# A change to a kernel

A Trainium2 kernel in raw Bass. Each change is traced through the code before it is run; then its result is given, and at the end why.

## The inputs

The reference program's inputs, by name, type and shape:

~~~text
x: float32 [16, 64, 512]
ctx_4096: float32 [16, 64, 512]
pos_BxS2: int32 [16, 64]
mask_BxSxS2_ik0: int32 [16, 64, 64]
L0_xattn_Wq: float32 [64, 64]
L0_xattn_bq: float32 [64]
L0_xattn_Wk: float32 [64, 64]
L0_xattn_bk: float32 [64]
L0_xattn_Wv: float32 [64, 64]
L0_xattn_bv: float32 [64]
L0_xattn_Wo: float32 [64, 64]
L0_xattn_bo: float32 [64]
L0_ffn_Wg: float32 [1376, 512]
L0_ffn_Wu: float32 [1376, 512]
L0_ffn_Wd: float32 [512, 1376]
L0_ffn_ag: float32 [1376]
L0_ffn_au: float32 [1376]
L0_ffn_ad: float32 [512]
L1_xattn_Wq: float32 [512, 4096]
L1_xattn_Wk: float32 [512, 1024]
L1_xattn_Wv: float32 [512, 1024]
L1_xattn_Wo: float32 [4096, 512]
L1_ffn_gate_w: float32 [512, 8]
L1_ffn_expert_w: float32 [8, 512, 512]
~~~

## The kernel

This version passes the check below. Parts that the changes do not touch are left out, as marked.

~~~python
from contextlib import ExitStack
import concourse.bass as bass
import numpy as np
from concourse import mybir
F32 = mybir.dt.float32
F32R = mybir.dt.float32r
I32 = mybir.dt.int32
U32 = mybir.dt.uint32
ALU = mybir.AluOpType
ACT = mybir.ActivationFunctionType
AX_X = mybir.AxisListType.X
P = 128
BATCH, SEQ, E = 16, 64, 512
TT = BATCH * SEQ // P
EC = E // P
EPS = 1e-5
WARM_UP = 7
WH, WD, WIN = 8, 8, 16
BLK = 16
KEYS = 2 * BLK
PAD = WIN // 2
UNIT_T = 128
UNITS_PER_TILE = E // UNIT_T
# ... lines 24 to 26 left out
GRP = HEADS // KVH
QC = GRP * HD
KVC = 2 * HD
MAX_POS, THETA = 512, 10000.0
MASKED = -1e9
EXPERTS = 8
# ... lines 33 to 40 stand in the diff
    c[:, C_ID:C_HM] = np.eye(P)
    c[:, C_HM:C_HH] = (p[:, None] % SEQ) // WD == np.arange(WH)
    c[:, C_HH:C_BAND] = (p[:, None] % (SEQ // 2)) // WD == np.arange(WH // 2)
    j, t = np.arange(KEYS), p % BLK
    inside = (j[None] >= t[:, None]) & (j[None] < t[:, None] + WIN)
    c[:, C_BAND:C_IOTA] = np.where(inside, 0.0, -1e30)
    e = np.arange(EXPERTS)
    c[:, C_IOTA:C_BASE] = e
# ... lines 49 to 55 stand in the diff
def rotary_table():
    inv = (1.0 / np.float32(THETA) ** (np.arange(0, HD, 2, dtype=np.float32) / np.float32(HD))).astype(np.float32)
    f = np.arange(MAX_POS, dtype=np.float32)[:, None] * inv[None]
    return np.concatenate([np.cos(f), np.cos(f), np.sin(f), -np.sin(f)], -1).astype(np.float32)
def live(n, total):
    return not isinstance(n, int) or 0 <= n < total
# ... lines 62 to 76 left out
def views(room, *sizes):
    ends = np.cumsum(sizes).tolist()
    return [room[:, end - size:end] for end, size in zip(ends, sizes)]
def allocator(nc, stack):
    def sb(name, shape, dt=F32):
        return stack.enter_context(nc.sbuf_tensor(name, shape, dt))
    def sem(name):
        return stack.enter_context(nc.semaphore(name))
    return sb, sem
def norm_stats(nc, vec, src, tiles, stats, mv, veps, sem_stats, sem_aggr, sem_veps, loaded=None):
# ... lines 87 to 95 left out
    nc.vector.tensor_scalar(veps[:, some], mv[:, some, 1], EPS, None, ALU.add).then_inc(sem_veps, 1)
class NormedRows:
# ... lines 98 to 101 left out
    def __init__(self, nc, sh, st, name, rows):
        sem = allocator(nc, st)[1]
        self.nc, self.sh = nc, sh
        self.stats, self.mv, self.veps, self.std, self.rstd, self.spare = sh.norm_buffers
        self.rows = rows
        (self.counted, self.aggregated, self.eps_added, self.rooted, self.inverted, self.normed, self.transposed,
         self.high_done, self.low_done) = (sem(name + x) for x in
# ... lines 109 to 122 left out
    def aggregate(self, vec, t, slot):
        one = slice(slot, slot + 1)
        self.nc.vector.bn_aggr(self.mv[:, slot, :], self.stats[:, slot, :]).then_inc(self.aggregated, 1)
        vec.wait_ge(self.aggregated, t + 1)
        self.nc.vector.tensor_scalar(self.veps[:, one], self.mv[:, one, 1], EPS, None, ALU.add).then_inc(self.eps_added, 1)
    def root(self, act, t, slot):
        one = slice(slot, slot + 1)
        act.wait_ge(self.eps_added, t + 1)
        self.nc.scalar.activation(self.std[:, one], self.veps[:, one], ACT.Sqrt).then_inc(self.rooted, 1)
    def normalise(self, vec, t, slot):
        one = slice(slot, slot + 1)
        vec.wait_ge(self.rooted, t + 1)
        self.nc.vector.reciprocal(self.rstd[:, one], self.std[:, one]).then_inc(self.inverted, 1)
        vec.wait_ge(self.inverted, t + 1)
        self.nc.vector.tensor_scalar(self.row(t, slot).unsqueeze(1), self.sh.X[:, bass.ds(t, 1), :], self.mv[:, one, 0],
                                     self.rstd[:, one], ALU.subtract, ALU.mult).then_inc(self.normed, 1)
# ... lines 139 to 146 left out
    def high(self, act, t, bank):
        act.wait_ge(self.transposed, t + 3)
        self.nc.scalar.activation(self.sh.NTh[:, :, t * P:(t + 1) * P], bank.rearrange("p (c n) -> p c n", c=EC),
                                  ACT.Copy).then_inc(self.high_done, 1)
# ... lines 151 to 184 left out
def window_attention(nc, sh, d, norm, ffn):
# ... lines 186 to 189 left out
    with ExitStack() as st:
        sb, sem = allocator(nc, st)
# ... lines 192 to 211 left out
        blank = sb("wa_blank", [P, E])
# ... lines 213 to 219 left out
        x_loaded, ctx_loaded = ([part for a, b in LOADS for part in [sem(f"wa_{x}{a}")] * (b - a)] for x in ("x", "ctx"))
# ... lines 221 to 223 left out
        S = {x: sem("wa_" + x) for x in names}
        with nc.Block() as block:
            @block.sync
            def _(sp):
                def load(dst, name, done, a, b):
                    sp.dma_start(dst[:, a:b, :], d[name][2 * a:2 * b, :, :].rearrange("(t b) s e -> (b s) t e", b=2)
                                 ).then_inc(done[a], 16)
                load(sh.X, "x", x_loaded, *LOADS[0])
                sp.dma_start(sh.const[:], d["consts"][:, :C_BASE]).then_inc(S["const_loaded"], 16)
# ... lines 233 to 235 left out
                load(sh.CTX, "ctx", ctx_loaded, *LOADS[0])
                load(sh.X, "x", x_loaded, *LOADS[1])
                load(sh.CTX, "ctx", ctx_loaded, *LOADS[1])
                sp.wait_ge(S["zeroed"], 2)
                sp.wait_ge(S["const_loaded"], 16)
                for e in range(EXPERTS):
                    sp.dma_start(d["slots"][e * CAP:(e + 1) * CAP, :].rearrange("(a p) e -> p a e", p=P),
                                 blank[:].unsqueeze(1).broadcast_to([P, CAP // P, E])).then_inc(S["const_loaded"], 16)
                ffn.first_loads(sp)
                sp.wait_ge(S["const_loaded"], 16 + 16 * EXPERTS)
            @block.tensor
            def _(pe):
                pe.wait_ge(S["zeroed"], 1)
                for _ in range(WARM_UP):
                    nc.tensor.matmul(PJ, wT[:, 0, :], wT[:].rearrange("p a b -> p (a b)"), start=True, stop=True)
                pe.wait_ge(S["const_loaded"], 16)
                pe.wait_ge(S["loaded"], 128)
                for b2 in range(2):
# ... lines 254 to 259 left out
                def project_context(t, which, done):
                    ctx = sh.CTX[:, bass.ds(t, 1), :].rearrange("p a e -> p (a e)")
                    nc.tensor.matmul(PJ, wT[:, which, :], ctx, start=True, stop=True).then_inc(done, 1)
                def step(n, u, t):
                    q = u % 4
                    if live(t + 1, TT):
                        if q == 0:
                            if not isinstance(t, int) or t >= 0:
                                pe.wait_ge(S["v_ready"], t + 1)
                            if not isinstance(t, int) or t >= 2:
                                pe.wait_ge(norm.low_done, t - 1)
# ... lines 271 to 279 left out
                    if q == 3 and live(t - 2, TT - 1):
                        if live(t + 1, TT):
                            pe.wait_ge(S["v_ready"], t + 2)
                        else:
                            pe.wait_ge(norm.low_done, t - 1)
# ... lines 285 to 310 left out
                    if live(n, UNITS):
                        for g in range(2):
                            for i in range(4):
                                for b2 in range(2):
                                    rows = slice(b2 * SEQ, (b2 + 1) * SEQ)
# ... lines 316 to 338 left out
                    if live(m, UNITS):
                        for g in range(2):
                            for quarter in range(4):
                                for i in range(4):
                                    rows = slice(i * KEYS, (i + 1) * KEYS)
# ... lines 344 to 352 left out
            def _(vec):
                def statistics(k, tiles):
# ... lines 355 to 357 left out
                    nc.vector.reciprocal(rstd[:, some], std[:, some]).then_inc(S["rstd"], 1)
                    vec.wait_ge(S["rstd"], k)
                statistics(1, range(FIRST))
                vec.wait_ge(S["const_loaded"], 16)
# ... lines 362 to 367 left out
                def normalise(t, slot):
                    if not isinstance(t, int) or t >= 2:
                        vec.wait_ge(S["q_mm"], t - 1)
                    one = bass.ds(t, 1)
                    nc.vector.tensor_scalar(xn[:, slot:slot + 1, :], sh.X[:, one, :], mv[:, one, 0], rstd[:, one],
                                            ALU.subtract, ALU.mult).then_inc(S["normed"], 1)
                def add_bias(t, which, mm, dst, ready):
                    vec.wait_ge(S[mm], t + 1)
                    nc.vector.tensor_scalar(dst, PJ, bias[:, which:which + 1], None, ALU.add).then_inc(S[ready], 1)
# ... lines 377 to 379 left out
                def step(n, u, t):
# ... lines 381 to 387 left out
                    if live(m, UNITS):
                        vec.wait_ge(S["banded"], m + 1)
                        nc.vector.reduce_max(mx[:, w, :], sm[:, w, :, :], AX_X).then_inc(S["maxed"], 1)
# ... lines 391 to 403 left out
                    if q == 1 and live(t - 2, TT - 1):
                        norm.count(vec, t - 2, slot)
                        norm.await_count(vec, t - 2)
# ... lines 407 to 412 left out
                    if live(m, UNITS):
                        vec.wait_ge(S["exped"], m + 1)
                        nc.vector.reduce_sum(su[:, w, :], sm[:, w, :, :], AX_X).then_inc(S["summed"], 1)
                        vec.wait_ge(S["summed"], m + 1)
                        nc.vector.reciprocal(rc[:, w, :], su[:, w, :]).then_inc(S["recip"], 1)
# ... lines 418 to 433 left out
                    if live(m, UNITS):
# ... lines 435 to 437 left out
                        nc.vector.scalar_tensor_tensor(x, AO.rearrange("p (a e) -> p a e", a=1), bias[:, 3:4], x,
                                                       ALU.add, ALU.add).then_inc(S["x_added"], 1)
                    m = n - 4
                    if live(m, UNITS):
# ... lines 442 to 445 left out
                        for h in range(HH):
                            part = OH[:, :, h * 2 * BLK:(h + 1) * 2 * BLK]
                            if h == 0:
                                nc.vector.tensor_scalar(own, part, hh4[:, h:h + 1], None, ALU.mult).then_inc(S["selected"], 1)
                            else:
                                vec.wait_ge(S["selected"], (HH - 1) * m + h)
                                nc.vector.scalar_tensor_tensor(own, part, hh4[:, h:h + 1], own, ALU.mult,
                                                               ALU.add).then_inc(S["selected" if h < HH - 1 else "oh_copied"], 1)
# ... lines 454 to 460 left out
            def _(gp):
                nc.gpsimd.memset(wT[:], 0.0).then_inc(S["zeroed"], 1)
                nc.gpsimd.memset(blank[:], 0.0).then_inc(S["zeroed"], 1)
                nc.gpsimd.memset(ffn.agu, 0.0).then_inc(ffn.agu_zeroed, 1)
                for padded in (kp, vp):
                    nc.gpsimd.memset(padded[:, :, 0:PAD], 0.0).then_inc(S["padded"], 1)
                    nc.gpsimd.memset(padded[:, :, PAD + E:], 0.0).then_inc(S["padded"], 1)
                norm.give_credits(gp)
                gp.wait_ge(S["const_loaded"], 16)
                def step(n, u, t):
# ... lines 471 to 477 left out
                    if live(m, UNITS):
                        gp.wait_ge(S["recip"], m + 1)
                        s = sm[:, w, :, :]
                        nc.gpsimd.tensor_tensor(s, s, rc[:, w, :].unsqueeze(2).broadcast_to([P, 16, KEYS]),
                                                ALU.mult).then_inc(S["probs"], 1)
                    if live(n, UNITS):
                        gp.wait_ge(S["keyed"], n + 1)
                        s = sm[:, u % 4, :, :]
                        nc.gpsimd.tensor_tensor(s, s, band.unsqueeze(1).broadcast_to([P, 16, KEYS]),
                                                ALU.add).then_inc(S["banded"], 1)
                pipeline(gp, step, *STEPS)
            @block.scalar
            def _(act):
# ... lines 491 to 495 left out
                act.wait_ge(S["const_loaded"], 16)
                def step(n, u, t):
# ... lines 498 to 502 left out
                    if live(m, UNITS):
# ... lines 504 to 506 left out
                        nc.scalar.activation(vt[:, (u - 3) % 2, :, :].rearrange("p g x -> p (g x)"), VT,
                                             ACT.Copy).then_inc(S["vt_copied"], 1)
# ... lines 509 to 524 left out
                    if isinstance(n, int) and c < TT:
                        act.wait_ge(S["ct_tr"], c + 1)
                        nc.scalar.activation(sh.CTh[:, :, c * P:(c + 1) * P], CT[c % 2].rearrange("p (c n) -> p c n", c=EC),
                                             ACT.Copy).then_inc(S["ct_hi"], 1)
# ... lines 529 to 532 left out
class GatedInputs:
    SIZE = 7 * E + 2 * IT
    def __init__(self, nc, st, room, d):
        sem = allocator(nc, st)[1]
# ... lines 537 to 543 left out
    def load(self, sp, i, slot):
        w, done = width(i), self.loaded[slot]
        rows = bass.ds(i * P, w)
# ... lines 547 to 561 left out
def gated_ffn(nc, sh, d, norm, ffn, next_norm, cross, spent):
    HALF = TT * P // 2
    STEPS = (0, 4, 10, IT + 2, 2, 2)
    with ExitStack() as st:
        sb, sem = allocator(nc, st)
# ... lines 567 to 577 left out
        T = [sh.PS[:, 0, :], sh.PS[:, 1, :]]
        G, U = sh.PS[:, 2, :], sh.PS[:, 3, :]
        D = sh.PS[:, 4:8, :]
        names = ("columns d_scaled g_tr u_tr d_tr g_hi u_hi d_hi g_split u_split d_split "
                 "g_mm u_mm silu gated h_hi h_split d_mm added").split()
        S = {x: sem("ff_" + x) for x in names}
# ... lines 584 to 807 left out
class CrossInputs:
    SPLITS = {10: (0, 1), 11: (2,), 12: (3,)}
    def __init__(self, nc, sh, st, d):
        sb, sem = allocator(nc, st)
        self.nc, self.sh, self.d = nc, sh, d
        self.raw = sb("ca_raw", [P, 2, QC])
# ... lines 814 to 884 left out
def cross_attention(nc, sh, d, norm, next_norm, cross):
# ... lines 886 to 889 left out
    with ExitStack() as st:
        sb, sem = allocator(nc, st)
        ident = sh.const[:, C_ID:C_HM]
        raw, kvraw, wq, cap, cosT, sinT = cross.raw, cross.kvraw, cross.wq, cross.cap, cross.cosT, cross.sinT
# ... lines 894 to 911 left out
        S = {x: sem("ca_" + x) for x in names}
# ... lines 913 to 923 left out
        with nc.Block() as block:
            @block.sync
            def _(sp):
# ... lines 927 to 938 left out
                for p in range(EC):
                    sp.wait_ge(S["w_split"], 8 * KVH - 1 + p)
                    sp.dma_start(raw[:, p % 2, :], d["experts"][0, p * P:(p + 1) * P, :]).then_inc(cross.raw_loaded[p % 2], 16)
# ... lines 942 to 952 left out
            def _(pe):
                def step(n, u, g):
                    past = not isinstance(n, int)
                    t, j = u % TT, u % 2
                    if live(n, UNITS):
# ... lines 958 to 969 left out
                        if not past and j == 0 and n < TT:
                            pe.wait_ge(norm.low_done, n + 3)
# ... lines 972 to 980 left out
                    rows, tiles, banks = rows_due(n)
# ... lines 982 to 1019 left out
                    if live(m, UNITS):
# ... lines 1021 to 1023 left out
                        for b2 in range(2):
                            rows = slice(b2 * SEQ, (b2 + 1) * SEQ)
# ... lines 1026 to 1030 left out
            def _(act):
# ... lines 1032 to 1038 left out
                def step(n, u, g):
                    past = not isinstance(n, int)
                    rows, tiles, banks = rows_due(n)
# ... lines 1042 to 1055 left out
                    if live(n, UNITS):
# ... lines 1057 to 1062 left out
                        nc.scalar.activation(V[:, u % 4, :], KV[:, HD:], ACT.Copy).then_inc(S["kv_copied"], 1)
                    m = n - 3
                    if live(m, UNITS):
# ... lines 1066 to 1068 left out
                        nc.scalar.activation(pT, PP, ACT.Copy).then_inc(S["pp_copied"], 1)
# ... lines 1070 to 1091 left out
            def _(vec):
                norm.await_credits(vec)
# ... lines 1094 to 1096 left out
                def step(n, u, g):
                    past = not isinstance(n, int)
                    t, j = u % TT, u % 2
                    rows, tiles, banks = rows_due(n)
                    if tiles:
                        if n == UNITS:
                            rows.await_credits(vec)
# ... lines 1104 to 1108 left out
                    if live(m, UNITS):
                        vec.wait_ge(S["exped"], m + 1)
                        nc.vector.reduce_sum(su[:, w, :], sm[:, w, :, :], AX_X).then_inc(S["summed"], 1)
                        vec.wait_ge(S["summed"], m + 1)
                        nc.vector.reciprocal(rc[:, w, :], su[:, w, :]).then_inc(S["recip"], 1)
# ... lines 1114 to 1122 left out
                    if live(m, UNITS):
                        vec.wait_ge(S["o_mm"], m + 1)
                        x = sh.X[:, (t - 5) % TT, :]
                        nc.vector.tensor_tensor(x, x, O, ALU.add).then_inc(S["added"], 1)
# ... lines 1127 to 1143 left out
                    if live(m, UNITS):
# ... lines 1145 to 1148 left out
                        nc.vector.scalar_tensor_tensor(
                            s.rearrange("p (h b) k -> p h (b k)", h=2), SC.rearrange("p (h k) -> p h k", h=2), HD ** -0.5,
                            cap[:, (t - 2) % TT, :].unsqueeze(1).broadcast_to([P, 2, P]),
                            ALU.mult, ALU.min).then_inc(S["capped"], 1)
                        vec.wait_ge(S["capped"], m + 1)
                        nc.vector.reduce_max(mx[:, w, :], s, AX_X).then_inc(S["maxed"], 1)
# ... lines 1155 to 1158 left out
            def _(gp):
# ... lines 1160 to 1175 left out
                def step(n, u, g):
# ... lines 1177 to 1179 left out
                    if live(m, UNITS):
                        gp.wait_ge(S["recip"], m + 1)
                        s = sm[:, w, :, :]
                        nc.gpsimd.tensor_tensor(s, s, rc[:, w, :].unsqueeze(2).broadcast_to([P, 4, SEQ]),
                                                ALU.mult).then_inc(S["probs"], 1)
                    if past or n != 0:
                        weights_low(n, u, g)
                    if live(n, UNITS):
# ... lines 1188 to 1191 left out
                        if not past and n == 2:
                            gp.wait_ge(norm.transposed, TT + 2)
                        parts = [x[:, 0:2 * PAIR].rearrange("p (m b q) -> p m b q", m=2, b=4) for x in (xc, xs)]
                        last = nc.gpsimd.tensor_tensor(qT[:, slot, j, :, :].rearrange("p b (m q) -> p m b q", m=2),
                                                       *parts, ALU.add)
                        if j == 1:
                            last = nc.gpsimd.tensor_tensor(kT[:, slot, :], xc[:, 2 * PAIR:], xs[:, 2 * PAIR:], ALU.add)
                        last.then_inc(S["roped"], 1)
                    m, w = n - 2, u % 2
                    if live(m, UNITS):
                        gp.wait_ge(S["maxed"], m + 1)
                        s = sm[:, w, :, :]
                        nc.gpsimd.tensor_tensor(s, s, mx[:, w, :].unsqueeze(2).broadcast_to([P, 4, SEQ]),
# ... lines 1205 to 1208 left out
                for p in range(EC):
                    gp.wait_ge(S["kv_hi"], p + 1)
                    low(split_source(p - EC, p - EC + 2 * TT, 0)[0]).then_inc(S["kv_split"], 1)
                first_wo_low(range(2))
                pipeline(gp, step, 0, *STEPS[1:])
# ... lines 1214 to 1226 stand in the diff
        xr, yr = (x.rearrange("p (a e) -> p a e", e=E) for x in views(sh.room, XR * E, YR * E))
        lg = sb("rf_lg", [P, TT, EXPERTS])
        top = sb("rf_top", [P, TT, EXPERTS])
        at = sb("rf_at", [P, TT, EXPERTS], U32)
        atf = sb("rf_atf", [P, TT, 2])
        pick = sb("rf_pick", [P, TT, 2, EXPERTS])
        both = sb("rf_both", [P, TT, EXPERTS])
        sofar = sb("rf_sofar", [P, EXPERTS])
        rank = sb("rf_rank", [P, TT, EXPERTS])
# ... lines 1236 to 1242 stand in the diff
        over = sb("rf_over", [P, EXPERTS, EXPERTS])
        tiles_of, ends = sb("rf_tiles_of", [P, EXPERTS]), sb("rf_ends", [P, EXPERTS])
        upsum = sb("rf_upsum", [P, EXPERTS, EXPERTS])
        passed = sb("rf_passed", [P, SLOT_TILES, EXPERTS - 1])
        before = sb("rf_before", [P, SLOT_TILES, EXPERTS - 1])
        expert, ahead, row = (sb("rf_" + x, [P, SLOT_TILES]) for x in ("expert", "ahead", "row"))
        in_ring = sb("rf_in_ring", [P, SLOT_TILES])
        plan_f = sb("rf_plan_f", [P, 3, SLOT_TILES])
        plan = sb("rf_plan", [P, 3, SLOT_TILES], I32)
        free_f = sb("rf_free_f", [P, EXPERTS])
        free_at = sb("rf_free_at", [P, EXPERTS], I32)
        T = [sh.PS[:, 0, :], sh.PS[:, 1, :]]
        LG, RK = ([sh.PS[:, first + step, 0:TT * EXPERTS].rearrange("p (t e) -> p t e", e=EXPERTS) for step in (0, 2)]
                  for first in (2, 3))
        TOTAL = sh.PS[:, 6, 0:EXPERTS]
# ... lines 1258 to 1264 stand in the diff
        S = {x: sem("rf_" + x) for x in names}
        with nc.Block() as block:
            @block.sync
            def _(sp):
                sp.dma_start(table[:], d["consts"][:, C_BASE:C_END]).then_inc(S["table_loaded"], 16)
                for k in range(EC, CHUNKS):
                    if k >= EC + RAW:
                        sp.wait_ge(S["w_split"], k - RAW + 1)
# ... lines 1273 to 1279 stand in the diff
            def place(e):
                return e % RING
            def raw_turn(k):
                return 16 * ((k - EC) // RAW + 1)
            @block.tensor
            def _(pe):
                def logits(tiles):
                    for t in tiles:
# ... lines 1288 to 1292 left out
                def ranks(tiles):
                    some = slice(tiles[0], tiles[-1] + 1)
                    pe.wait_ge(S["merged"], some.stop if tiles is EARLY else TT + 1)
                    nc.tensor.matmul(RK[tiles is LATE][:, some, :], tri, both[:, some, :], start=True, stop=False)
                    if tiles is LATE:
                        nc.tensor.matmul(RK[tiles is LATE][:, some, :], one, sofar[:].unsqueeze(1).broadcast_to([P, len(tiles), EXPERTS]),
# ... lines 1299 to 1308 left out
                pe.wait_ge(norm.low_done, TT + 1)
# ... lines 1310 to 1314 left out
                def turn(j):
                    pe.wait_ge(row_loaded[j % XR], 16 * (j // XR + 1))
# ... lines 1317 to 1321 left out
                pe.wait_ge(S["planned"], 1)
                turn(0)
                for j in range(SLOT_TILES):
# ... lines 1325 to 1329 left out
                    if j >= 4:
                        pe.wait_ge(S["y_copied"], j - 3)
                    pe.wait_ge(S["w_split"], need)
                    place_of = slice(j % TT * P, (j % TT + 1) * P)
                    for c in range(EC):
                        hi, lo = (W[:, bass.ds(at_ring, 1), part, c, :].rearrange("p a n -> p (a n)") for part in range(2))
                        last = mm3(nc, D[:, j % 4, :], sh.NTh[:, c, place_of], sh.NTl[:, c, place_of], hi, lo,
                                   c == 0, c == EC - 1)
                    last.then_inc(S["d_mm"], 1)
            @block.scalar
            def _(act):
                def expert_high(e):
                    for p in range(EC):
                        k = e * EC + p
                        act.wait_ge(raw_loaded[k % RAW], raw_turn(k))
                        nc.scalar.activation(W[:, place(e), 0, p, :], raw[:, k % RAW, :], ACT.Copy).then_inc(S["w_hi"], 1)
                def fetch(j):
                    act.wait_ge(S["planned"], 1)
                    if j >= XR:
                        act.wait_ge(S["x_tr"], j - XR + 1)
# ... lines 1350 to 1355 stand in the diff
                    norm.root(act, t, t % 2)
                for t in LATE:
                    norm.high(act, t, T[t % 2])
                for e in (1, 2, 3):
                    expert_high(e)
                act.wait_ge(S["weighed"], 1)
                nc.scalar.activation(e2[:], e2[:], ACT.Exp).then_inc(S["weighed"], 1)
                act.wait_ge(S["scattered"], 32 * TT)
                for j in range(XR):
                    fetch(j)
                for j in range(SLOT_TILES):
                    act.wait_ge(S["x_tr"], j + 1)
                    if j >= TT:
                        act.wait_ge(S["d_mm"], j - TT + 2)
                    nc.scalar.activation(sh.NTh[:, :, j % TT * P:(j % TT + 1) * P], T[j % 2].rearrange("p (c n) -> p c n", c=EC),
# ... lines 1371 to 1379 stand in the diff
                def expert_low(e):
                    for p in range(EC):
                        k = e * EC + p
                        gp.wait_ge(S["w_hi"], k - EC + 1)
                        nc.gpsimd.tensor_tensor(W[:, place(e), 1, p, :], raw[:, k % RAW, :], W[:, place(e), 0, p, :].bitcast(F32),
                                                ALU.subtract).then_inc(S["w_split"], 1)
                def scatter(tiles):
                    gp.wait_ge(S["slot_ready"], 1 if tiles is EARLY else 2)
                    for t in tiles:
                        for k in range(2):
                            gp.indirect_dma_start(d["slots"], bass.IndirectOffsetOnAxis(ap=slot[:, t, k:k + 1], axis=0),
                                                  norm.rows[t], None).then_inc(S["scattered"], 16)
                nc.gpsimd.memset(spare[:, 0:1], 0.0).then_inc(S["w_split"], EC)
                nc.gpsimd.memset(spare[:, 1:2], 0.0).then_inc(S["d_mm"], 1)
# ... lines 1394 to 1398 left out
                for e in range(RING, EXPERTS):
                    gp.wait_ge(S["planned"], 1)
                    done = gp.value_load(free_at[0:1, e - RING:e - RING + 1], min_val=1, max_val=SLOT_TILES + 1)
                    gp.wait_ge(S["d_mm"], done)
                    gp.sem_inc(S["planned"])
                    for p in range(EC):
                        k = e * EC + p
# ... lines 1406 to 1421 stand in the diff
                    some = slice(tiles[0], tiles[-1] + 1)
                    n = len(tiles)
                    vec.wait_ge(S["lg_mm"], some.stop)
                    nc.vector.tensor_copy(lg[:, some, :], LG[tiles is LATE][:, some, :]).then_inc(S["chain"], 1)
                    vec.wait_ge(S["chain"], counted + 1)
# ... lines 1427 to 1432 left out
                    nc.vector.tensor_copy(atf[:, some, :], at[:, some, 0:2]).then_inc(S["chain"], 1)
                    vec.wait_ge(S["chain"], counted + 2)
                    nc.vector.tensor_tensor(pick[:, some], iota.unsqueeze(1).unsqueeze(1).broadcast_to([P, n, 2, EXPERTS]),
                                            atf[:, some, :].unsqueeze(3).broadcast_to([P, n, 2, EXPERTS]),
                                            ALU.is_equal).then_inc(S["chain"], 1)
                    vec.wait_ge(S["chain"], counted + 3)
                    nc.vector.tensor_tensor(both[:, some, :], pick[:, some, 0, :], pick[:, some, 1, :], ALU.add
                                            ).then_inc(S["merged"], n)
                def give_slots(tiles, counted, turn):
# ... lines 1442 to 1444 left out
                    nc.vector.tensor_tensor(rank[:, some, :], RK[tiles is LATE][:, some, :], base.unsqueeze(1).broadcast_to([P, n, EXPERTS]),
                                            ALU.add).then_inc(S["chain"], 1)
# ... lines 1447 to 1451 left out
                    nc.vector.reduce_sum(slotf[:, some, :], placed[:, some], AX_X).then_inc(S["chain"], 1)
                    vec.wait_ge(S["chain"], counted + 3)
                    nc.vector.tensor_copy(slot[:, some, :], slotf[:, some, :]).then_inc(S["slot_ready"], 1)
# ... lines 1455 to 1458 left out
                nc.vector.reduce_sum(sofar[:], both[:, 0:TT - 2, :].rearrange("p t e -> p e t"), AX_X).then_inc(S["merged"], 1)
# ... lines 1460 to 1464 left out
                nc.vector.tensor_tensor(e2[:], top[:, :, 1], top[:, :, 0], ALU.subtract).then_inc(S["weighed"], 1)
# ... lines 1466 to 1470 left out
                nc.vector.tensor_tensor(over[:], tall(TOTAL, EXPERTS), wide(step_row, EXPERTS), ALU.is_gt).then_inc(S["chain"], 1)
                vec.wait_ge(S["chain"], 13)
                nc.vector.reduce_sum(tiles_of[:], over[:], AX_X).then_inc(S["chain"], 1)
                vec.wait_ge(S["chain"], 14)
                nc.vector.tensor_tensor(upsum[:], upto, wide(tiles_of[:], EXPERTS), ALU.mult).then_inc(S["chain"], 1)
                vec.wait_ge(S["chain"], 15)
                nc.vector.reduce_sum(ends[:], upsum[:], AX_X).then_inc(S["chain"], 1)
# ... lines 1478 to 1480 left out
                nc.vector.tensor_scalar(free_f[:], ends[:], 1.0, None, ALU.add).then_inc(S["chain"], 1)
                vec.wait_ge(S["chain"], 18)
                nc.vector.tensor_tensor(before[:], passed[:], wide(tiles_of[:, 0:EXPERTS - 1], SLOT_TILES), ALU.mult
                                        ).then_inc(S["chain"], 1)
                nc.vector.reduce_sum(expert[:], passed[:], AX_X).then_inc(S["chain"], 1)
                nc.vector.tensor_copy(free_at[:], free_f[:]).then_inc(S["chain"], 1)
                vec.wait_ge(S["chain"], 21)
                nc.vector.reduce_sum(ahead[:], before[:], AX_X).then_inc(S["chain"], 1)
                nc.vector.tensor_scalar(in_ring[:], expert[:], float(RING), -float(RING), ALU.is_ge, ALU.mult).then_inc(S["chain"], 1)
                nc.vector.tensor_scalar(plan_f[:, 1, :], expert[:], float(EC), float(EC), ALU.mult, ALU.add).then_inc(S["chain"], 1)
                vec.wait_ge(S["chain"], 24)
                nc.vector.tensor_tensor(plan_f[:, 0, :], expert[:], in_ring[:], ALU.add).then_inc(S["chain"], 1)
                nc.vector.tensor_tensor(row[:], tile_no, ahead[:], ALU.subtract).then_inc(S["chain"], 1)
                vec.wait_ge(S["chain"], 26)
                nc.vector.tensor_scalar(row[:], row[:], float(P), None, ALU.mult).then_inc(S["chain"], 1)
                vec.wait_ge(S["chain"], 27)
                nc.vector.scalar_tensor_tensor(plan_f[:, 2, :], expert[:], float(CAP), row[:], ALU.mult, ALU.add
                                               ).then_inc(S["chain"], 1)
                vec.wait_ge(S["chain"], 28)
                nc.vector.tensor_scalar(plan_f[:, 2, :], plan_f[:, 2, :], float(EXPERTS * CAP - P), None, ALU.min
                                        ).then_inc(S["chain"], 1)
# ... lines 1502 to 1549 stand in the diff
        sh = Shared()
        sh.X = st.enter_context(nc.sbuf_tensor("X", [P, TT, E], F32))
        sh.const = st.enter_context(nc.sbuf_tensor("const", [P, C_BASE], F32))
        sh.PS = st.enter_context(nc.psum_tensor("PS", [P, 8, 512], F32))
        sh.NTh, sh.NTl, sh.CTh, sh.CTl = (
            st.enter_context(nc.sbuf_tensor(x, [P, EC, TT * P], F32R)) for x in ("NTh", "NTl", "CTh", "CTl"))
        d["slots"], d["outs"] = (nc.dram_tensor(x, (rows, E), F32).ap()
                                 for x, rows in (("slots", EXPERTS * CAP), ("outs", SLOT_TILES * P)))
        sh.norm_buffers = NormedRows.buffers(allocator(nc, st)[0])
        sh.qT = st.enter_context(nc.sbuf_tensor("qT", [P, 4 * E], F32))
        norm1, norm2 = (NormedRows(nc, sh, st, name, views(sh.qT, E, E, E, E)[2:]) for name in ("n1", "n2"))
        sh.room = st.enter_context(nc.sbuf_tensor("room", [P, GatedInputs.SIZE], F32))
        ffn = GatedInputs(nc, st, sh.room, d)
        with nc.sbuf_tensor("CTX", [P, TT, E], F32) as sh.CTX:
            spent = window_attention(nc, sh, d, norm1, ffn)
        sh.W = st.enter_context(nc.sbuf_tensor("W", [P, RING, 2, EC, E], F32R))
        cross = CrossInputs(nc, sh, st, d)
        q_rows = views(sh.qT, E, E, E, E)
        norm3 = NormedRows(nc, sh, st, "n3", q_rows[:2] + views(cross.cosT, E, E) + views(cross.sinT, E, E) + q_rows[2:])
# ... lines 1569 to 1593 left out
~~~

## The check

Each version is built for the chip and then run in the instruction-level simulator with its race detector on. The run must end, and the outputs must be finite and agree with the reference within bounds. A version can fail by a data race, a semaphore race, a deadlock, NaN or inf, wrong values, a read of memory that it has not written, or a refusal by the build. The simulator fills memory that was never written with NaN and refuses most reads of bytes that still belong to an earlier tile.

## Change 1, to the kernel above

~~~diff
--- before.py
+++ after.py
@@ -33,8 +33,9 @@
 CAP = BATCH * SEQ
 SLOT_TILES = 2 * CAP // P + EXPERTS - 1
 RING = 4
-(C_ID, C_HM, C_HH, C_BAND, C_IOTA, C_BASE, C_STEP, C_LE, C_TILE, C_TRI, C_ONE, C_END) = np.cumsum(
-    [0, P, WH, WH // 2, KEYS, EXPERTS, EXPERTS, EXPERTS, EXPERTS * EXPERTS, SLOT_TILES, P, P]).tolist()
+YR = 3
+(C_ID, C_HM, C_HH, C_BAND, C_IOTA, C_BASE, C_STEP, C_LE, C_TILE, C_TURN, C_TRI, C_ONE, C_END) = np.cumsum(
+    [0, P, WH, WH // 2, KEYS, EXPERTS, EXPERTS, EXPERTS, EXPERTS * EXPERTS, SLOT_TILES, SLOT_TILES + 1, P, P]).tolist()
 def shape_constants():
     c = np.zeros((P, C_END), np.float32)
     p = np.arange(P)
@@ -49,7 +50,8 @@
     c[:, C_BASE:C_STEP] = CAP * e
     c[:, C_STEP:C_LE] = P * e
     c[:, C_LE:C_TILE] = (e[None] <= e[:, None]).reshape(-1)
-    c[:, C_TILE:C_TRI] = np.arange(SLOT_TILES)
+    c[:, C_TILE:C_TURN] = np.arange(SLOT_TILES)
+    c[:, C_TURN:C_TRI] = np.arange(SLOT_TILES + 1).reshape(-1, YR).T.reshape(-1)
     c[:, C_TRI:C_ONE] = p[:, None] < p[None]
     c[:, C_ONE:C_END] = 1.0
     return c
@@ -1214,13 +1216,15 @@
 def routed_ffn(nc, sh, d, norm, cross):
     EARLY, LATE = range(TT - 2), range(TT - 2, TT)
     CHUNKS = EXPERTS * EC
-    XR, YR, RAW = 3, 3, 4
+    XR, RAW = 3, 4
+    HELD = TT + RAW
     with ExitStack() as st:
         sb, sem = allocator(nc, st)
         W, gw = sh.W, cross.gw
         iota = sh.const[:, C_IOTA:C_BASE]
         table = sb("rf_table", [P, C_END - C_BASE])
-        base, step_row, upto, tile_no, tri, one = views(table, EXPERTS, EXPERTS, EXPERTS * EXPERTS, SLOT_TILES, P, P)
+        base, step_row, upto, tile_no, turn_no, tri, one = views(
+            table, EXPERTS, EXPERTS, EXPERTS * EXPERTS, SLOT_TILES, SLOT_TILES + 1, P, P)
         upto = upto.rearrange("p (a b) -> p a b", a=EXPERTS)
         ident = sh.const[:, C_ID:C_HM]
         raw = sb("rf_raw", [P, RAW, E])
@@ -1236,7 +1240,14 @@
         placed = sb("rf_place", [P, TT, 2, EXPERTS])
         slotf = sb("rf_slotf", [P, TT, 2])
         slot = sb("rf_slot", [P, TT, 2], I32)
-        out_slot = sb("rf_out_slot", [P, TT, 2], I32)
+        ordered = sb("rf_ordered", [P, 2, TT])
+        out_slot = sb("rf_out_slot", [P, 2, TT], I32)
+        low_first = sb("rf_low_first", [P, 2, TT])
+        part_wt = sb("rf_part_wt", [P, 2, 2, TT])
+        use_wt = sb("rf_use_wt", [P, 2, TT])
+        sooner = sb("rf_sooner", [P, 2, SLOT_TILES + 1])
+        stores_f = sb("rf_stores_f", [P, 2 * YR])
+        stores = sb("rf_stores", [P, 2 * YR], I32)
         spare = sb("rf_spare", [P, 2])
         e2, s2 = sb("rf_e2", [P, TT]), sb("rf_s2", [P, TT])
         wt = sb("rf_wt", [P, 2, TT])
@@ -1258,7 +1269,8 @@
         D = sh.PS[:, 4:8, :]
         raw_loaded = [sem(f"rf_raw{x}") for x in range(RAW)]
         row_loaded = [sem(f"rf_row{x}") for x in range(XR)]
-        fetched = [sem(f"rf_fetched{x}") for x in range(RAW)]
+        fetched = [sem(f"rf_fetched{x}") for x in range(HELD)]
+        held = norm.rows + [raw[:, x, :] for x in range(RAW)]
         kept = [sem(f"rf_kept{x}") for x in range(YR)]
         names = ("lg_mm found merged rank_mm slot_ready scattered chain weighed planned w_hi w_split x_tr x_hi x_lo d_mm "
                  "y_copied stored combined table_loaded").split()
@@ -1273,7 +1285,7 @@
                     e, p = k // EC, k % EC
                     sp.dma_start(raw[:, k % RAW, :], d["experts"][e, p * P:(p + 1) * P, :]).then_inc(raw_loaded[k % RAW], 16)
                 for t in range(TT):
-                    sp.wait_ge(S["combined"], 2 * t + 2)
+                    sp.wait_ge(S["combined"], TT + t + 1)
                     sp.dma_start(d["out"][2 * t:2 * t + 2, :, :].rearrange("b s e -> (b s) e"),
                                  sh.X[:, t, :]).then_inc(S["stored"], 16)
                 sp.wait_ge(S["stored"], 16 * TT)
@@ -1350,6 +1362,10 @@
                     start = act.value_load(plan[0:1, 2, j:j + 1], min_val=0, max_val=EXPERTS * CAP - P)
                     act.dma_start(xr[:, j % XR, :], d["slots"][bass.ds(start, P), :]).then_inc(row_loaded[j % XR], 16)
                 def keep(j):
+                    act.wait_ge(S["d_mm"], j + 2)
+                    if j >= YR:
+                        act.wait_ge(kept[j % YR], 16 * (j // YR))
+                    nc.scalar.activation(yr[:, j % YR, :], D[:, j % 4, :], ACT.Copy).then_inc(S["y_copied"], 1)
                     act.wait_ge(S["y_copied"], j + 1)
                     act.dma_start(d["outs"][j * P:(j + 1) * P, :], yr[:, j % YR, :]).then_inc(kept[j % YR], 16)
                 for t in LATE:
@@ -1371,9 +1387,8 @@
                                          ACT.Copy).then_inc(S["x_hi"], 1)
                     if j + XR < SLOT_TILES:
                         fetch(j + XR)
-                    if j >= 2:
-                        keep(j - 2)
-                keep(SLOT_TILES - 2)
+                    if j >= 1:
+                        keep(j - 1)
                 keep(SLOT_TILES - 1)
             @block.gpsimd
             def _(gp):
@@ -1406,16 +1421,18 @@
                         gp.wait_ge(raw_loaded[k % RAW], raw_turn(k))
                         nc.gpsimd.tensor_copy(W[:, place(e), 0, p, :], raw[:, k % RAW, :]).then_inc(S["w_hi"], 1)
                     expert_low(e)
-                for j in range(SLOT_TILES - YR, SLOT_TILES):
-                    gp.wait_ge(kept[j % YR], 16 * (j // YR + 1))
                 gp.wait_ge(S["slot_ready"], 3)
-                for t in range(TT):
-                    for k in range(2):
-                        n = 2 * t + k
-                        if n >= RAW:
-                            gp.wait_ge(S["combined"], n - RAW + 1)
-                        gp.indirect_dma_start(raw[:, n % RAW, :], None, d["outs"],
-                                              bass.IndirectOffsetOnAxis(ap=out_slot[:, t, k:k + 1], axis=0)).then_inc(fetched[n % RAW], 16)
+                for k in range(2):
+                    for x in range(YR):
+                        done = gp.value_load(stores[0:1, YR * k + x:YR * k + x + 1], min_val=16, max_val=16 * (SLOT_TILES // YR + 1))
+                        gp.wait_ge(kept[x], done)
+                        gp.sem_inc(S["planned"])
+                    for t in range(TT):
+                        n = k * TT + t
+                        if n >= HELD:
+                            gp.wait_ge(S["combined"], n - HELD + 1)
+                        gp.indirect_dma_start(held[n % HELD], None, d["outs"],
+                                              bass.IndirectOffsetOnAxis(ap=out_slot[:, k, t:t + 1], axis=0)).then_inc(fetched[n % HELD], 16)
             @block.vector
             def _(vec):
                 def choose(tiles, counted, found):
@@ -1502,48 +1519,63 @@
                 vec.wait_ge(S["chain"], 29)
                 nc.vector.tensor_copy(plan[:], plan_f[:]).then_inc(S["planned"], 1)
                 def compact_slots():
+                    nc.vector.tensor_tensor(sooner[:], turn_no.unsqueeze(1).broadcast_to([P, 2, SLOT_TILES + 1]),
+                                            ends[:, EXPERTS - 2:].unsqueeze(2).broadcast_to([P, 2, SLOT_TILES + 1]), ALU.is_lt
+                                            ).then_inc(S["chain"], 1)
+                    vec.wait_ge(S["chain"], 30)
+                    nc.vector.reduce_sum(stores_f[:], sooner[:].rearrange("p a (x i) -> p (a x) i", x=YR), AX_X).then_inc(S["chain"], 1)
                     nc.vector.tensor_tensor(ends[:], ends[:], tiles_of[:], ALU.subtract).then_inc(S["chain"], 1)
-                    vec.wait_ge(S["chain"], 30)
+                    vec.wait_ge(S["chain"], 32)
+                    nc.vector.tensor_scalar(stores_f[:], stores_f[:], 16.0, None, ALU.mult).then_inc(S["chain"], 1)
                     nc.vector.scalar_tensor_tensor(ends[:], ends[:], float(P), base, ALU.mult, ALU.subtract).then_inc(S["chain"], 1)
-                    vec.wait_ge(S["chain"], 31)
+                    vec.wait_ge(S["chain"], 34)
+                    nc.vector.tensor_copy(stores[:], stores_f[:]).then_inc(S["chain"], 1)
                     nc.vector.tensor_tensor(rank[:], rank[:], wide(ends[:], TT), ALU.add).then_inc(S["chain"], 1)
-                    vec.wait_ge(S["chain"], 32)
+                    vec.wait_ge(S["chain"], 36)
                     nc.vector.tensor_tensor(placed[:], pick[:], rank[:].unsqueeze(2).broadcast_to([P, TT, 2, EXPERTS]), ALU.mult
                                             ).then_inc(S["chain"], 1)
-                    vec.wait_ge(S["chain"], 33)
+                    vec.wait_ge(S["chain"], 37)
                     nc.vector.reduce_sum(slotf[:], placed[:], AX_X).then_inc(S["chain"], 1)
-                    vec.wait_ge(S["chain"], 34)
-                    nc.vector.tensor_copy(out_slot[:], slotf[:]).then_inc(S["slot_ready"], 1)
-                def copy_out(j):
-                    vec.wait_ge(S["d_mm"], j + 2)
-                    if j >= YR:
-                        vec.wait_ge(kept[j % YR], 16 * (j // YR))
-                    nc.vector.tensor_copy(yr[:, j % YR, :], D[:, j % 4, :]).then_inc(S["y_copied"], 1)
+                    vec.wait_ge(S["chain"], 38)
+                    nc.vector.tensor_tensor(ordered[:, 0, :], slotf[:, :, 0], slotf[:, :, 1], ALU.min).then_inc(S["chain"], 1)
+                    nc.vector.tensor_tensor(ordered[:, 1, :], slotf[:, :, 0], slotf[:, :, 1], ALU.max).then_inc(S["chain"], 1)
+                    nc.vector.tensor_tensor(low_first[:, 0, :], slotf[:, :, 0], slotf[:, :, 1], ALU.is_lt).then_inc(S["chain"], 1)
+                    nc.vector.tensor_tensor(low_first[:, 1, :], slotf[:, :, 0], slotf[:, :, 1], ALU.is_gt).then_inc(S["chain"], 1)
+                    vec.wait_ge(S["chain"], 42)
+                    nc.vector.tensor_copy(out_slot[:], ordered[:]).then_inc(S["slot_ready"], 1)
+                def weigh():
+                    vec.wait_ge(S["weighed"], 2)
+                    nc.vector.tensor_scalar(s2[:], e2[:], 1.0, None, ALU.add).then_inc(S["chain"], 1)
+                    vec.wait_ge(S["chain"], 43)
+                    nc.vector.reciprocal(wt[:, 0, :], s2[:]).then_inc(S["chain"], 1)
+                    vec.wait_ge(S["chain"], 44)
+                    nc.vector.tensor_tensor(wt[:, 1, :], e2[:], wt[:, 0, :], ALU.mult).then_inc(S["chain"], 1)
+                    vec.wait_ge(S["chain"], 45)
+                    nc.vector.tensor_tensor(part_wt[:, 0], low_first[:], wt[:, 0:1, :].broadcast_to([P, 2, TT]), ALU.mult
+                                            ).then_inc(S["chain"], 1)
+                    for k in range(2):
+                        nc.vector.tensor_tensor(part_wt[:, 1, k, :], low_first[:, 1 - k, :], wt[:, 1, :], ALU.mult
+                                                ).then_inc(S["chain"], 1)
+                    vec.wait_ge(S["chain"], 48)
+                    nc.vector.tensor_tensor(use_wt[:], part_wt[:, 0], part_wt[:, 1], ALU.add).then_inc(S["chain"], 1)
                 for j in range(SLOT_TILES):
                     vec.wait_ge(S["x_hi"], j + 1)
                     tok = slice(j % TT * P, (j % TT + 1) * P)
                     nc.vector.tensor_tensor(sh.NTl[:, :, tok], T[j % 2].rearrange("p (c n) -> p c n", c=EC),
                                             sh.NTh[:, :, tok].bitcast(F32), ALU.subtract).then_inc(S["x_lo"], 1)
-                    if j:
-                        copy_out(j - 1)
                     if j == 3:
                         compact_slots()
-                copy_out(SLOT_TILES - 1)
-                vec.wait_ge(S["weighed"], 2)
-                nc.vector.tensor_scalar(s2[:], e2[:], 1.0, None, ALU.add).then_inc(S["chain"], 1)
-                vec.wait_ge(S["chain"], 35)
-                nc.vector.reciprocal(wt[:, 0, :], s2[:]).then_inc(S["chain"], 1)
-                vec.wait_ge(S["chain"], 36)
-                nc.vector.tensor_tensor(wt[:, 1, :], e2[:], wt[:, 0, :], ALU.mult).then_inc(S["chain"], 1)
-                vec.wait_ge(S["chain"], 37)
-                for t in range(TT):
-                    x = sh.X[:, t, :]
-                    for k in range(2):
-                        n = 2 * t + k
-                        vec.wait_ge(fetched[n % RAW], 16 * (n // RAW + 1))
+                    if j == 4:
+                        weigh()
+                vec.wait_ge(S["chain"], 49)
+                for k in range(2):
+                    for t in range(TT):
+                        n = k * TT + t
+                        x = sh.X[:, t, :]
+                        vec.wait_ge(fetched[n % HELD], 16 * (n // HELD + 1))
                         if k:
-                            vec.wait_ge(S["combined"], n)
-                        nc.vector.scalar_tensor_tensor(x, raw[:, n % RAW, :], wt[:, k, t:t + 1], x, ALU.mult, ALU.add
+                            vec.wait_ge(S["combined"], t + 1)
+                        nc.vector.scalar_tensor_tensor(x, held[n % HELD], use_wt[:, k, t:t + 1], x, ALU.mult, ALU.add
                                                        ).then_inc(S["combined"], 1)
 def two_layers_kernel(nc, d):
     with ExitStack() as st:
~~~

### Trace

1. Hunks in order.
- Constants: `YR = 3` becomes global; columns `C_TURN:C_TRI` are added, `SLOT_TILES + 1` wide.
- `shape_constants`: fills the turn columns.
- Head of `routed_ffn`: `HELD = TT + RAW`, a `turn_no` view of `table`.
- Buffers: `ordered`, `out_slot` as [P,2,TT], `low_first`, `part_wt`, `use_wt`, `sooner`, `stores_f`, `stores`.
- Semaphores: 12 `fetched` instead of 4; `held` = 8 norm rows plus 4 `raw` slots.
- sync: output store waits `combined` at TT+t+1.
- scalar: `keep` now copies D banks 4 to 7 into `yr`; it is called with j-1.
- gpsimd: fixed `kept` waits replaced by values loaded from `stores`; gathers run k outer, t inner.
- vector: `compact_slots` extended, `copy_out` removed, `weigh` moved to j == 4, combine loop reordered.

2. Constant widths. TT=8, CAP=1024, SLOT_TILES=16+7=23, so the turn block is 24 wide. `np.arange(24).reshape(-1, 3).T.reshape(-1)` gives 0,3,..,21 then 1,4,..,22 then 2,5,..,23. The `views(table, ...)` sizes 8,8,64,23,24,128,128 follow the C_ order exactly. `tri` and `one` still find their own columns.

3. `stores`. `sooner` compares 24 turn numbers with `ends[:, 6:]`, broadcast to [P,2,24]. The rearrange to `p (a x) i` has strides 24 and 8 with x=3, which merge; the result [P,6,8] reduces into [P,6]. Entry 3k+x is the number of tiles j with j%3==x and j<ends[6+k]. Times 16, this is the value `kept[x]` has once those stores landed. With ends=23: x=0 gives 8, so 128, which equals `16 * (23 // 3 + 1)`. x=2 gives 2,5,..,20, so 7 and 112, while `kept[2]` reaches exactly 112. The minimum of 16 needs ends[6] at least 3. Seven of eight experts hold most of 2048 assignments, so ordinary routing gives far more.

4. Chain counts. Start at 29: sooner 30; stores_f and the `ends` subtraction 32; scaled stores_f and ends 34; stores and rank 36; placed 37; slotf 38; four ordering operations 42. `weigh`: 43, 44, 45, then part_wt 46, 47, 48, and use_wt 49. Each `wait_ge(S["chain"], ...)` matches. Could the subtraction overwrite `ends` while `sooner` reads it? The wait for 30 stands between. `out_slot` is read by gpsimd after slot_ready 3, and the `stores` copy is complete by the wait for 36 ahead of it. The in-place updates read values that were waited for.

5. Ordering of slots. `ordered[0]` is the minimum compact slot. A token picks two distinct experts, so the lower one is at most 6 and its row lies in a tile below ends[6]; the higher lies below ends[7]. The k=0 and k=1 waits therefore cover the rows read. Weights: if s0<s1, low_first is (1,0), use_wt[0]=wt0 and use_wt[1]=wt1. If s0>s1, it is (0,1), use_wt[0]=wt1 and use_wt[1]=wt0. Both pairs are right.

6. `keep` on scalar. j=0 waits d_mm 2 (one increment is the gpsimd memset), copies bank 4 to yr[0], waits y_copied 1 and issues the store. j=3 first waits kept[0] at 16, so the old store has read yr[0]. j=22 waits kept[1] at 112: stores 1,4,..,19 are 7, right. PE before tile j≥4 waits y_copied j-3, so bank j%4 was copied. Only one store per `kept[x]` is in flight, so the Trainium skill's warning (DMA: Bandwidth & Descriptors) about two DMAs filling one semaphore does not bite. The copy's completion is waited on before its DMA.

7. Does the extra blocking deadlock? In iteration j scalar writes NTh(j), issues fetch(j+3), then waits for matmul j-1. That needs x_lo of j-1, which vector writes after x_hi(j-1), already signalled. It also needs w_split from gpsimd, whose waits are on raw loads and on d_mm of experts four earlier. Row j was fetched three iterations before, so a transpose of tile j ahead of matmul j-1 is also served. The lines between `turn` and the matmul are left out. The vector loop now waits on neither D nor kept. No cycle appears in what is printed.

8. `held` reuse. norm3 rows are 2+2+2+2=8, each E wide, so n=0..7 go to rows 0..7, n=8..11 to raw, n=12..15 to rows 0..3. Can a gather overwrite a row a scatter still reads? Scalar waits `S["scattered"]` at 32*TT=256 before the first fetch; row_loaded, d_mm and kept follow from it, and gpsimd waits kept. Transposes of those rows precede on PE.

9. Raw slots. The removed loop waited for all `kept`, which implied that gpsimd's own reads of `raw` had ended. Could n=8 overwrite `raw[0]` while `expert_low(7)` still reads it? The k=1 waits cover every tile below ends[7], expert 7's included, and its matmuls need w_split `need` = 7*4+4 = 32. That closes it whenever expert 7 has a token; with 1024 tokens an empty expert is improbable. The k=0 gathers do not touch `raw`.

10. Reuse n=12..15 waits combined 1..4, meaning operations n=0..3 finished reading rows 0..3. `fetched[0]` then reaches 32, which the vector expects through `16 * (n // HELD + 1)`. X: k=1 waits combined t+1, after the k=0 write of that tile. The store waits 8+t+1, exactly when n=8+t is done; t=7 needs 16.

11. DRAM overlap. k=0 gathers read `outs` while later stores write other tiles. By index the rows are disjoint (step 5). Would a whole-tensor view of an indirect access flag it? The scatters to `slots` already run with no waits between them and pass, which suggests treatment by actual rows; this remains a risk.

12. Stores of tiles at or beyond ends[7] are no longer awaited by anyone. They write rows never gathered. Sixteen combines and the final output stores come after the loop, so they probably land before the end. The code after the block is left out.

13. Operands and space. New vector operations are fp32 in SBUF with one copy to I32; scalar reads fp32 PSUM, which is legal. Growth is about 0.7 KiB per partition; the total cannot be formed. There are eight more semaphores, and that sum is hidden too. `gp.sem_inc(S["planned"])` runs only after gpsimd passed planned 1, so it cannot satisfy the first wait falsely.

14. Weighing. No printed step leads to a failure. The riskiest new access is the k=0 gather from `outs` beside later stores, closed by `gp.wait_ge(kept[x], done)` with counts below ends[6]. Next come the `raw` reuse and the unawaited tail stores. A pass is expected.

Verdict before the run: it passes the check (chance of passing: 82 in 100).

### Result

The version failed with a semaphore race.

~~~text
SemaphoreRace: The program ends on core 0 but no engine of the core is ordered after these semaphore increments. Wait for each on core 0 before the program ends (a plain Pool drain also waits for Pool's own DMAs):
  semaphore $247 rf_kept0: Activation (I-11974) (incremented it to 128)
  semaphore $248 rf_kept1: Activation (I-11979) (incremented it to 128)
  semaphore $249 rf_kept2: Activation (I-11966) (incremented it to 112)
~~~

## Trying a fix

Step 12 found it: stores at or beyond ends[7] are awaited by nobody. The message's 128, 128 and 112 are the final counts of `kept[0]`, `kept[1]` and `kept[2]`; the change deleted their wait. It belongs after scalar's last `keep`, leaving gpsimd's early gathers unhindered.

~~~diff
--- before.py
+++ after.py
@@ -1391,4 +1391,6 @@
                         keep(j - 1)
                 keep(SLOT_TILES - 1)
+                for j in range(SLOT_TILES - YR, SLOT_TILES):
+                    act.wait_ge(kept[j % YR], 16 * (j // YR + 1))
             @block.gpsimd
             def _(gp):
~~~

For j = 20, 21 and 22 the scalar engine waits for `kept[2]` at 112, `kept[0]` at 128 and `kept[1]` at 128, the three final counts. All 23 stores are issued by then, so the waits cannot deadlock, and they use no memory or semaphore. What remains is a second fault hidden by this message, such as gathers from `outs` beside later stores or the reuse of `raw`; that risk looks small. Chance of passing: 90 in 100.

The patched version passed the check.

The pass confirms that waits for the three final counts on scalar close the report; the version was not run on a chip. It cures the fault and leaves the early gathers in place. "awaited by nobody" is too wide: scalar's reuse waits cover every store up to tile 19. Still to mend: with expert 7 empty, gpsimd's waits do not order its last `raw` reads before the k=1 gathers.

## Why change 1 failed

The rule behind the message is that some engine must be ordered after every DMA's semaphore increment before the program ends. Until the change, the removed Pool loop `for j in range(SLOT_TILES - YR, SLOT_TILES)` did this whatever the routing; the loaded `done` does it only when `ends[7]` reaches the last tiles, and a pending tile 20 means that it was at most 20 on the check's input. Harm on a chip is unclear: the late stores write rows of `outs` that no gather reads.

The trace in hindsight. Step 12 reached the place and dismissed it: "Stores of tiles at or beyond ends[7] are no longer awaited by anyone", yet "they probably land before the end". The first sentence is also too wide: only the stores of tiles 20, 21 and 22 can be left without a wait. The step weighed only the data and assumed that likely timing replaces a wait for a completion increment. The removed loop was the only printed wait for all three final counts, and sync ends on `sp.wait_ge(S["stored"], 16 * TT)`, which in the changed version does not cover those counts on the check's input.

Step 3 tested the new counts only at `ends=23`, a total at which they equal the old waits. At 20 they are 112, 112 and 96, each 16 short.

Step 9 closed the reuse of `raw` on an empty expert being "improbable", which bounds a likelihood and orders nothing. Step 11 left its question about early gathers from `outs` as a risk; the patched version keeps those gathers and passed on the check's input.

To carry over. When fixed waits on DMA completions become waits for data-dependent counts, compare the smallest loaded count with each semaphore's final value. Some engine of the core must be ordered after every remaining DMA increment before the program ends, even when nothing reads the stored data.
